# A change to a kernel

A Trainium2 kernel in raw Bass. Each change is traced through the code before it is run; then its result is given, and at the end why.

## The inputs

From the reference program:

~~~python
kernel_name = 'mk_xattn_seq_d1_seqx_r4_2f63df'
_drawn_inputs = setup_inputs
def setup_inputs(seed: int=0):
    np.random.seed(seed)
    _w = jnp.asarray
    def _rec_inputs():
        import jax
        import jax.numpy as jnp
        _rk = jax.random.key(seed)
        x = -0.0003929 + 0.9999 * jax.random.normal(jax.random.fold_in(_rk, 1), (8, 512, 256), jnp.float32)
        _lenS = 512 - jax.random.randint(jax.random.fold_in(_rk, 7), (8,), 0, max(1, 512 // 4) + 1, jnp.int32)
        _lenS2 = 512 - jax.random.randint(jax.random.fold_in(_rk, 8), (8,), 0, max(1, 512 // 4) + 1, jnp.int32)
        _ctx_1024P = jax.random.normal(jax.random.fold_in(_rk, 11), (8, 16, 256), jnp.float32)
        _ctx_1024c = jax.random.dirichlet(jax.random.fold_in(_rk, 511), 0.3 * jnp.ones((16,), jnp.float32), (8, 512))
        _ctx_1024t = jnp.einsum('bsk,bkd->bsd', _ctx_1024c, _ctx_1024P)
        _ctx_1024t = _ctx_1024t * jax.lax.rsqrt(jnp.mean(jnp.square(_ctx_1024t)) + 1e-12) * 0.953939
        ctx_1024 = 0.000227908 + 0.99994 * (_ctx_1024t + 0.3 * jax.random.normal(jax.random.fold_in(_rk, 611), (8, 512, 256), jnp.float32))
        itok_BxS_0_255 = jax.random.randint(jax.random.fold_in(_rk, 12), (8, 512), 0, 64, jnp.int32)
        return (x, ctx_1024, itok_BxS_0_255)
    x, ctx_1024, itok_BxS_0_255 = _rec_inputs()
    def _L0_xattn_setup():
        import jax, jax.numpy as jnp
        import numpy as np
        import math
        EPS_RMS = 1.1920929e-07
        EPS_DEN = 1e-06
        def rmsnorm(x, gamma):
            ms = jnp.mean(x * x, axis=-1, keepdims=True)
            return x * jax.lax.rsqrt(ms + EPS_RMS) * gamma
        key = jax.random.key(seed)
        ks = jax.random.split(key, 8)
        B, T, K, D = (4, 1024, 64, 256)
        x_tokens = jax.random.normal(ks[0], (B, T, D), dtype=jnp.float32)
        ctx = jax.random.normal(ks[1], (B, K, D), dtype=jnp.float32)
        idx = jnp.sort(jax.random.randint(ks[2], (B, T), 0, K), axis=-1)
        s = 1.0 / math.sqrt(D)
        Wq = jax.random.normal(ks[3], (D, D), dtype=jnp.float32) * s
        Wk = jax.random.normal(ks[4], (D, D), dtype=jnp.float32) * s
        Wv = jax.random.normal(ks[5], (D, D), dtype=jnp.float32) * s
        Wo = jax.random.normal(ks[6], (D, D), dtype=jnp.float32) * s
        return {'x_tokens': x_tokens, 'ctx': ctx, 'ctx_index_per_token': idx, 'gamma_q': jnp.ones((D,), jnp.float32), 'gamma_kv': jnp.ones((D,), jnp.float32), 'Wq': Wq, 'Wk': Wk, 'Wv': Wv, 'Wo': Wo}
    _L0_xattn_all = _L0_xattn_setup()
    _L0_xattn_in = {k: v for k, v in _L0_xattn_all.items() if k in ('gamma_q', 'gamma_kv', 'Wq', 'Wk', 'Wv', 'Wo')}
    del _L0_xattn_all
    return {'x': x, 'ctx_1024': ctx_1024, 'itok_BxS_0_255': itok_BxS_0_255, 'L0_xattn_gamma_q': _L0_xattn_in['gamma_q'], 'L0_xattn_gamma_kv': _L0_xattn_in['gamma_kv'], 'L0_xattn_Wq': _L0_xattn_in['Wq'], 'L0_xattn_Wk': _L0_xattn_in['Wk'], 'L0_xattn_Wv': _L0_xattn_in['Wv'], 'L0_xattn_Wo': _L0_xattn_in['Wo']}
def setup_inputs(seed=0):
    import zlib
    import numpy as np
    out = dict(_drawn_inputs(seed))
    spreads = {'L0_xattn_gamma_q': (1.0, 0.2), 'L0_xattn_gamma_kv': (1.0, 0.2)}
    factors = {}
    for name, (base, spread) in spreads.items():
        noise = np.random.default_rng([zlib.crc32(name.encode()), seed]).standard_normal(out[name].shape)
        drawn = base * np.exp(spread * noise) if base else spread * noise
        out[name] = jnp.asarray(drawn.astype(out[name].dtype))
    for name, factor in factors.items():
        out[name] = (out[name] * factor).astype(out[name].dtype)
    return out
~~~

## The kernel

This version passes the check below. Parts that the changes do not touch are left out, as marked.

~~~python
from contextlib import ExitStack
import concourse.bass as bass
from concourse import mybir
F32 = mybir.dt.float32
F32R = mybir.dt.float32r
I32 = mybir.dt.int32
ALU = mybir.AluOpType
ACT = mybir.ActivationFunctionType
AX = mybir.AxisListType
B, S, D, H = 8, 512, 256, 16
HD = D // H
P = 128
KC = D // P
TPB = S // P
NT = B * TPB
NP = NT // 2
WIN = 3
BLK = 64
ROWS = BLK + WIN - 1
# ... lines 20 to 22 left out
SQ_SCALE = (HD * EPS_DEN / D) ** 0.5
DEN_LEAST = HD * EPS_DEN * EPS_RMS
AHEAD = 2
# ... lines 26 to 39 left out
    for sem, n in waits:
        eng.wait_ge(sem, n)
def over_batches(eng, body, alone=1):
    for b in range(alone):
        body(b)
    with eng.Fori(alone, B - AHEAD) as b:
        body(b)
    for b in range(B - AHEAD, B):
        body(b)
GROUPS = ((0,), (1,), (2, 3), (4, 5), (6, 7))
# ... lines 50 to 55 stand in the diff
            return stack.enter_context(nc.sbuf_tensor(name, shape, dt))
        def pb(name, shape):
            return stack.enter_context(nc.psum_tensor(name, shape, F32))
        def sem(name):
            return stack.enter_context(nc.semaphore(name))
        wq_hl = sb("wq_hl", [P, 2, KC, D], F32R)
        wkv_hl = sb("wkv_hl", [P, 2, KC, 2 * D], F32R)
        wo_hl = sb("wo_hl", [P, 2, KC, D], F32R)
        gamma_sb = sb("gamma_sb", [P, 2, KC])
        gq_sb = gamma_sb[:, 0, :]
# ... lines 66 to 89 left out
        x_sb = sb("x_sb", [P, NT, D])
# ... lines 91 to 124 left out
        score = sb("score", [P, 2, 2 * WIN * H])
        w_raw = sb("w_raw", [P, 2 * WIN * H])
        den = sb("den", [P, 2, H])
        den_max = sb("den_max", [P, 2, H])
        den_inv = sb("den_inv", [P, 2, H])
        w_sb = sb("w_sb", [P, 2, 2 * WIN * H])
        v_sb = sb("v_sb", [P, 2, 2 * WIN * D])
        wv = sb("wv", [P, 2, 2 * WIN * D])
        aT_hl = sb("aT_hl", [P, 2, 2, 2, KC, P], F32R)
        o_sb = sb("o_sb", [P, 2, 2 * D])
# ... lines 135 to 138 left out
        w_tile = by_tile(w_sb)
        v_tile = by_tile(v_sb)
        wv_tile = by_tile(wv)
        o_tile = by_tile(o_sb)
        spread_i32 = wv[:, 0, 0:S].bitcast(I32)
        wo_raw = wv[:, 1, 0:KC * D].rearrange("p (k n) -> p k n", k=KC)
        wq_raw = v_tile[:, TPB - 1, 0:KC * D].rearrange("p (k n) -> p k n", k=KC)
        wkv_raw = o_sb[:, :, :].rearrange("p t d -> p (t d)").rearrange("p (k n) -> p k n", k=KC)
# ... lines 147 to 156 left out
        a_ps = pb("a_ps", [P, 512])
        o_ps = pb("o_ps", [P, 512])
# ... lines 159 to 161 left out
        first_keys = (a_ps[:, 0:D], o_ps[:, 0:D], kv_ps[:, 0:D])
        first_values = (v_ps[:, 0, 0:D], v_ps[:, 1, 0:D], a_ps[:, D:2 * D])
        shifted_ps = q_ps[:, 384:384 + WIN]
        last_banks = (a_ps, v_ps[:, 0, :])
        rect_ps = q_ps[:, 0:2 * WIN * H]
        den_ps = q_ps[:, 128:128 + 2 * H].rearrange("p (t h) -> p t h", t=2)
        inv_ps = q_ps[:, 192:192 + 2 * H].rearrange("p (t h) -> p t h", t=2)
# ... lines 169 to 178 left out
        norm_ps = [bank[0:rows, at:at + 2 * B].rearrange("r (n u) -> r n u", n=2)
                   for bank, rows, at in ((q_ps, ROWS, 256), (o_ps, P, 256))]
# ... lines 181 to 251 left out
        rectified = sem("rectified")
        squared = sem("squared")
        summed = sem("summed")
        bounded = sem("bounded")
        inverted = sem("inverted")
        pair_w = sem("pair_w")
        pair_wv = sem("pair_wv")
        pair_aT = sem("pair_aT")
        pair_ahigh = sem("pair_ahigh")
        pair_asplit = sem("pair_asplit")
# ... lines 262 to 267 stand in the diff
        last_ahigh = [sem(f"last_ahigh{s}") for s in range(2)]
        last_asplit = [sem(f"last_asplit{s}") for s in range(2)]
        last_o = [sem(f"last_o{s}") for s in range(2)]
        prior_res = sem("prior_res")
        last_res = [sem(f"last_res{s}") for s in range(2)]
        xT_high = sem("xT_high")
        xT_split = sem("xT_split")
        idx_loaded = sem("idx_loaded")
        ctx_squared = sem("ctx_squared")
        onehot_ready = sem("onehot_ready")
# ... lines 278 to 297 left out
        x_batch = x_sb[:, :, :].rearrange("p (b i) d -> p b i d", i=TPB)
        def weigh_tile(engine, i):
            return engine.tensor_tensor(
                wv_tile[:, i % 2, :].rearrange("p (a d) -> p a d", d=HD), v_tile[:, i, :].rearrange("p (a d) -> p a d", d=HD),
                w_tile[:, i, :].unsqueeze(2).to_broadcast([P, WIN * H, HD]), ALU.mult)
        def a_bank(t):
            return (a_ps, q_ps)[t % 2]
        def o_bank(t):
            return (o_ps, kv_ps)[t % 2]
# ... lines 307 to 322 left out
        def _(sp):
# ... lines 324 to 338 left out
            sp.dma_start(cT[:, AHEAD:B, :],
                         ctx_cols[AHEAD:B, 1].rearrange("b p k r -> p b (k r)")).then_inc(ctx_loaded, 16)
            sp.dma_start(wo_raw[:, :, :], wo).then_inc(wo_here, 16)
            def place_table(u, slot):
                dst = table[:, slot, :, :]
                for j in range(WIN):
                    sp.dma_start(dst[0:BLK, j, :].bitcast(F32), kv_hi[j:j + BLK, :].bitcast(F32)).then_inc(table_loaded, 16)
                sp.wait_ge(lo_ready, u + 1)
                for j in range(WIN):
                    sp.dma_start(dst[BLK:P, j, :].bitcast(F32), kv_lo[j:j + BLK, :].bitcast(F32)).then_inc(table_loaded, 16)
# ... lines 349 to 354 stand in the diff
                    sp.wait_ge(cols_split, g + 1)
                    load_columns(g + 2)
                def place_rows(b, n, src, half, here):
                    at = BLK * (b % 2) if n > 1 else 0
                    for j in range(WIN):
                        if n == 1:
                            to, frm = slice(half, half + BLK), slice(j, j + BLK)
                        else:
                            first, end = (1, BLK) if j == 0 else (0, BLK) if j == 1 else (0, BLK - 1)
                            to, frm = slice(half + first, half + end), slice(at + first + j - 1, at + end + j - 1)
                        sp.dma_start(table[to, b, j, :].bitcast(F32), src[frm, :].bitcast(F32)).then_inc(here, 16)
# ... lines 366 to 399 left out
                sp.dma_start(out[B - 1][:, 0:2, :], x_sb[:, NT - 4:NT - 2, :]).then_inc(stored, 16)
                sp.wait_ge(last_res[1], 1)
                sp.dma_start(out[B - 1][:, 3:4, :], x_sb[:, NT - 1:NT, :]).then_inc(stored, 16)
# ... lines 403 to 450 left out
        def _(pool):
# ... lines 452 to 458 left out
            for j in range(WIN):
                last = nc.gpsimd.affine_select(out=shift[:, j, :].rearrange("p (h r) -> p h r", h=2),
# ... lines 461 to 463 left out
            last.then_inc(shift_ready, 1)
# ... lines 465 to 470 left out
            def near():
                def square_contexts():
                    pool.wait_ge(ctx_first, 16)
                    pool.wait_ge(ctx_loaded, 16)
                    for n in range(AHEAD, EDGE):
                        last = nc.gpsimd.tensor_tensor(two_columns(two_sq[:, n - AHEAD]), two_contexts(n), two_contexts(n),
                                                       ALU.mult)
                    last.then_inc(cT_squared, 1)
                    edges = edge_columns.unsqueeze(2).to_broadcast([P, KC, P // B, B])
                    nc.gpsimd.tensor_tensor(edge_sq[:, :, :].rearrange("p k (n u) -> p k n u", u=B), edges, edges,
                                            ALU.mult).then_inc(cT_squared, 1)
                def columns_low(g):
                    pool.wait_ge(cols_high, g + 1)
                    nc.gpsimd.tensor_tensor(xT_hl[:, g % 2, 1].rearrange("p s k t -> p (s k t)"),
                                            xT[:, g % 2].rearrange("p s k t -> p (s k t)"),
                                            xT_hl[:, g % 2, 0].rearrange("p s k t -> p (s k t)").bitcast(F32),
                                            ALU.subtract).then_inc(cols_split, 1)
                def weigh(g):
                    pool.wait_ge(tile_v_copied, 2 * g + 2)
                    if g >= 2:
                        pool.wait_ge(pair_aT, g - 1)
                    pool.wait_ge(pair_w, g + 1)
# ... lines 493 to 499 stand in the diff
                        pool.wait_ge(tile_v_copied, NT - 2)
                        pool.wait_ge(pair_aT, NP - 3)
                        pool.wait_ge(pair_w, NP - 1)
                    return nc.gpsimd.tensor_tensor(
                        wv[:, 0, s * n:(s + 1) * n].rearrange("p (a d) -> p a d", d=HD),
                        v_sb[:, 0, s * n:(s + 1) * n].rearrange("p (a d) -> p a d", d=HD),
                        w_sb[:, 0, s * WIN * H:(s + 1) * WIN * H].unsqueeze(2).to_broadcast([P, WIN * H, HD]), ALU.mult)
                def weigh_last():
                    n = WIN * D
                    pool.wait_ge(tile_v_copied, NT - 1)
                    pool.wait_ge(pair_aT, NP - 2)
                    pool.wait_ge(pair_w, NP)
                    nc.gpsimd.tensor_tensor(
                        wv[:, 1, 0:n].rearrange("p (a d) -> p a d", d=HD),
                        v_sb[:, 1, 0:n].rearrange("p (a d) -> p a d", d=HD),
                        w_sb[:, 1, 0:WIN * H].unsqueeze(2).to_broadcast([P, WIN * H, HD]),
# ... lines 516 to 523 stand in the diff
                split_wo()
                for g in range(NP):
                    if g + 2 < NP:
                        columns_low(g + 2)
                    if g == NP - 1:
                        weigh_prior(0).then_inc(prior_wv, 1)
# ... lines 530 to 535 stand in the diff
                residual(NP - 3)
            def other():
                def split_columns(t, i):
                    pool.wait_ge(xT_high, t + 1)
                    nc.gpsimd.tensor_tensor(xT_hl[:, i // 2, 1, i % 2], xT[:, i // 2, i % 2],
                                            xT_hl[:, i // 2, 0, i % 2].bitcast(F32), ALU.subtract).then_inc(xT_split, 1)
                def residual(t, i):
                    pool.wait_ge(o_copied, t + 1)
                    nc.gpsimd.tensor_tensor(x_sb[:, t, :], o_tile[:, i % TPB, :], x_sb[:, t, :], ALU.add).then_inc(res_ready, 1)
                split_columns(0, 0)
# ... lines 546 to 568 left out
        def _(act):
# ... lines 570 to 574 left out
            def ctx_sqrt(g, slots, rows=ROWS):
                act.wait_ge(ctx_var, g + 1)
                nc.scalar.activation(c_root_all[0:rows, slots], c_var_all[0:rows, slots], ACT.Sqrt).then_inc(ctx_root, 1)
            def wkv_hi(k):
                act.wait_ge(wkv_here[k], 16)
                act.wait_ge(gamma_here, 16)
                nc.scalar.activation(wkv_hl[:, 0, k, :], wkv_raw[:, k, :], ACT.Copy,
                                     scale=gkv_sb[:, k:k + 1]).then_inc(wkv_high, 1)
            def wq_hi():
                act.wait_ge(wq_here, 16)
                for k in range(KC):
                    last = nc.scalar.activation(wq_hl[:, 0, k, :], wq_raw[:, k, :], ACT.Copy, scale=gq_sb[:, k:k + 1])
                last.then_inc(wq_high, 1)
            def near():
                def context_high(u):
                    if u == 1:
                        nc.scalar.activation(cT_hl[:, 0, :, :].rearrange("p k r -> p (k r)"), cT[:, u, :],
                                             ACT.Copy).then_inc(cT_high, 1)
# ... lines 593 to 596 left out
                    nc.scalar.activation(two_columns(cT_two[:, 0]), two_contexts(u), ACT.Copy).then_inc(cT_high, 1)
                def edge_columns_high():
                    act.wait_ge(ctx_first, 16)
                    act.wait_ge(ctx_loaded, 16)
                    nc.scalar.activation(edge_hl[:, 0, :, :], edge_columns, ACT.Copy).then_inc(edge_high, 1)
                def edge_rows_high():
                    act.wait_ge(edge_done, 1)
                    act.wait_ge(ctx_rms, 2)
                    nc.scalar.activation(edge_hi, edge_ps, ACT.Copy, scale=c_rms_all[0:B, EDGE:EDGE + 1]).then_inc(
                        edge_hi_ready, 1)
                def context_root_square(g, slots, rows=ROWS):
                    act.wait_ge(rms_step, 4 * g + 1)
                    nc.scalar.activation(norm_ps[g][:, 0, 0:slots.stop - slots.start], c_r0_all[0:rows, slots],
                                         ACT.Square).then_inc(rms_step, 1)
                def kv_high(u):
# ... lines 612 to 616 left out
                    rows = ROWS if u == 1 else P
                    nc.scalar.activation(kv_hi[0:rows, :], kv_ps[0:rows, :], ACT.Copy,
                                         scale=c_rms_all[0:rows, u:u + 1]).then_inc(hi_ready, 1)
                def first_columns_high(j):
                    act.wait_ge(ctx_first, 16)
                    nc.scalar.activation(first_hl[:, 0, j, :, :].rearrange("p k (h r) -> p k h r", h=2),
                                         first_cT[:, :, j:j + BLK].unsqueeze(2).to_broadcast([P, KC, 2, BLK]),
                                         ACT.Copy).then_inc(first_cT_high, 1)
                def first_keys_high(j):
                    act.wait_ge(first_k_ready, j + 1)
                    act.wait_ge(first_rms_ready, 1)
                    nc.scalar.activation(table[:, 0, j, 0:D], first_keys[j], ACT.Copy,
                                         scale=first_rms[:, j:j + 1]).then_inc(first_k_high, 1)
                def first_values_high(j):
                    act.wait_ge(*((kv_ready, 1) if j == WIN - 1 else (first_v_ready, j + 1)))
                    nc.scalar.activation(table[:, 0, j, D:2 * D], first_values[j], ACT.Copy,
                                         scale=first_rms[:, j:j + 1]).then_inc(
                        hi_ready if j == WIN - 1 else first_v_high, 1)
                def columns_high(g):
# ... lines 636 to 638 left out
                    nc.scalar.activation(xT_hl[:, g % 2, 0].rearrange("p s k t -> p (s k t)"),
                                         xT[:, g % 2].rearrange("p s k t -> p (s k t)"), ACT.Copy).then_inc(cols_high, 1)
# ... lines 641 to 646 left out
                def query_copy(g):
# ... lines 648 to 650 left out
                    nc.scalar.activation(q_sb[:, g % 2, :], q_ps[:, :], ACT.Copy).then_inc(pair_q, 1)
# ... lines 652 to 660 left out
                def values_copy(g, s):
                    n = WIN * D
                    act.wait_ge(tile_v, 2 * g + s + 1)
                    if g >= 2:
                        act.wait_ge(pair_wv, g - 1)
                    nc.scalar.activation(v_sb[:, g % 2, s * n:(s + 1) * n], v_win[:, 0:n], ACT.Copy).then_inc(tile_v_copied, 1)
                def square_tokens(g, s):
# ... lines 668 to 673 left out
                    nc.scalar.activation(x_sq[:, :], x_sb[:, t, :], ACT.Square, scale=SQ_SCALE,
                                         accum_out=x_ss[:, g % 2, s:s + 1]).then_inc(x_squared, 1)
                def attention_high(g, bank=a_ps):
                    act.wait_ge(pair_aT, g + 1)
                    if g >= 2:
                        act.wait_ge(pair_o, g - 1)
                    nc.scalar.activation(aT_hl[:, g % 2, 0].rearrange("p s k t -> p (s k t)"), bank[:, :],
                                         ACT.Copy).then_inc(pair_ahigh, 1)
                def attention_high_last(s):
                    act.wait_ge(last_aT[s], 1)
                    act.wait_ge(pair_o, NP - 2)
                    nc.scalar.activation(aT_hl[:, 1, 0, s].rearrange("p k t -> p (k t)"), k_ps[:, s, 0:D],
                                         ACT.Copy).then_inc(last_ahigh[s], 1)
                def copy_out(g):
# ... lines 688 to 694 stand in the diff
                        act.wait_ge(spread_done, b - 1)
                    nc.scalar.activation(spread_st[:, b % 2, :], spread_row[:, :], ACT.Copy,
                                         scale=batch_is[:, b:b + 1]).then_inc(spread_st_ready, 1)
                act.wait_ge(ctx_first, 16)
                nc.scalar.activation(cT_sq[:, 0:AHEAD, :, :].rearrange("p u k r -> p (u k r)"),
                                     cT[:, 0:AHEAD, :].rearrange("p u n -> p (u n)"), ACT.Square).then_inc(cT_squared, 1)
                for j in range(WIN):
                    first_columns_high(j)
                wkv_hi(0)
                ctx_sqrt(0, slice(0, AHEAD))
# ... lines 705 to 728 left out
                columns_high(3)
                make_onehot(1)
                values_copy(0, 1)
                square_tokens(1, 0)
                ctx_sqrt(1, slice(AHEAD, EDGE + 1), P)
                query_copy(2)
                values_copy(1, 0)
                square_tokens(1, 1)
                rectify(1)
                context_root_square(1, slice(AHEAD, EDGE + 1), P)
# ... lines 739 to 747 stand in the diff
                spread_columns(2)
                query_copy(3)
                square_tokens(2, 1)
                rectify(2)
                for g in range(3, NP):
                    copy_out(g - 3)
                    if g + 2 < NP:
                        columns_high(g + 2)
                    values_copy(g, 0)
                    square_tokens(g, 0)
                    attention_high(g - 2)
# ... lines 759 to 773 left out
                attention_high(NP - 2, kv_ps)
# ... lines 775 to 778 left out
                act.dma_start(out[B - 1][:, 2:3, :], x_sb[:, NT - 2:NT - 1, :]).then_inc(stored, 16)
            def other():
                def ctx_square(u, slot, loads):
# ... lines 782 to 784 left out
                    nc.scalar.activation(c_sq[:, :], c_rows[0:ROWS, slot, :], ACT.Square,
                                         accum_out=c_ss[:, slot:slot + 1]).then_inc(ctx_squared, 1)
                def ctx_high(u, slot):
                    if not is_first(u):
                        act.wait_ge(kv_ready, u)
                    nc.scalar.activation(cT_hl[:, 0, :, :].rearrange("p k r -> p (k r)"), cT[:, slot, :],
                                         ACT.Copy).then_inc(cT_high, 1)
                def kv_high(g, u, slot):
# ... lines 793 to 796 left out
                    nc.scalar.activation(kv_hi[0:ROWS, :], kv_ps[0:ROWS, :], ACT.Copy,
                                         scale=c_rms[:, slot:slot + 1]).then_inc(hi_ready, 1)
                def columns_high(t, i, loads):
                    act.wait_ge(xT_loaded[i // 2], loads)
                    nc.scalar.activation(xT_hl[:, i // 2, 0, i % 2], xT[:, i // 2, i % 2], ACT.Copy).then_inc(xT_high, 1)
                def attention_high(t, i, bank=a_ps):
                    act.wait_ge(aT_ready, t + 1)
                    nc.scalar.activation(aT_hl[:, 0, 0, i % 2].rearrange("p k t -> p (k t)"), bank[:, 0:D],
                                         ACT.Copy).then_inc(aT_high, 1)
                def copy_out(t, i):
                    act.wait_ge(o_ready, t + 1)
                    nc.scalar.activation(o_tile[:, i % TPB, :], o_ps[:, 0:D], ACT.Copy).then_inc(o_copied, 1)
# ... lines 809 to 813 left out
                def square_tokens(b, i):
# ... lines 815 to 821 left out
                    nc.scalar.activation(x_sq[:, :], x_sb[:, t, :], ACT.Square, scale=SQ_SCALE,
                                         accum_out=x_ss[:, i // 2, i % 2:i % 2 + 1]).then_inc(x_squared, 1)
                def body(b):
# ... lines 825 to 830 left out
                    for i in range(TPB):
                        t = TPB * b + i
                        if not is_first(b):
                            attention_high(t - LAG, i)
# ... lines 835 to 837 left out
                        nc.scalar.activation(q_tile[:, i % 2, :], q_ps[:, 0:D], ACT.Copy).then_inc(q_copied, 1)
# ... lines 839 to 848 left out
                        nc.scalar.activation(v_tile[:, i, :], v_win[:, 0:WIN * D], ACT.Copy).then_inc(v_copied, 1)
# ... lines 850 to 854 left out
                for t in range(NT - LAG, NT):
                    attention_high(t, t, a_bank(t))
            either(act, near, other)
        @block.vector
        def _(dve):
# ... lines 860 to 873 left out
            nc.vector.tensor_scalar(minus_row[:, :], row_and[:, :], -1.0, None, ALU.mult)
# ... lines 875 to 878 left out
            nc.vector.tensor_scalar(slope[:, :], group_of[:, :], 2.0, None, ALU.mult).then_inc(spread_step, 1)
            nc.vector.tensor_scalar(offset[:, :], group_of[:, :], 1.0, -1.0, ALU.mult, ALU.add).then_inc(spread_step, 1)
            dve.wait_ge(col_ready, 2)
            nc.vector.tensor_scalar(batch_i32[:, :], batch_i32[:, :], 31, None, ALU.bitwise_and).then_inc(spread_step, 1)
            nc.vector.scalar_tensor_tensor(one_less[:, :], row_of[:, :], minus_row[:, :], ones[:, 0:1], ALU.mult,
                                           ALU.add).then_inc(spread_step, 1)
            dve.wait_ge(spread_step, 4)
            nc.vector.tensor_scalar(batch_is[:, :], batch_i32[:, :], 0.0, None, ALU.is_equal).then_inc(spread_step, 1)
            for u in range(2):
                last = nc.vector.tensor_scalar(spread_row[:, u * BLK:(u + 1) * BLK], col_i32[:, :], slope[:, :],
                                               offset[:, :], ALU.mult, ALU.add)
            last.then_inc(spread_step, 1)
            def ctx_variance(g, slots, sums, rows=ROWS):
                if not is_first(g):
                    dve.wait_ge(ctx_rms, g)
                nc.vector.tensor_scalar(c_var_all[0:rows, slots], sums, 1.0 / D, EPS_RMS, ALU.mult, ALU.add).then_inc(ctx_var, 1)
            def wkv_low(k):
                dve.wait_ge(wkv_high, k + 1)
                nc.vector.scalar_tensor_tensor(wkv_hl[:, 1, k, :], wkv_raw[:, k, :], gkv_sb[:, k:k + 1],
                                               wkv_hl[:, 0, k, :].bitcast(F32), ALU.mult, ALU.subtract).then_inc(wkv_split, 1)
            def wq_low(k):
                dve.wait_ge(wq_high, 1)
                nc.vector.scalar_tensor_tensor(wq_hl[:, 1, k, :], wq_raw[:, k, :], gq_sb[:, k:k + 1],
                                               wq_hl[:, 0, k, :].bitcast(F32), ALU.mult, ALU.subtract).then_inc(wq_split, 1)
            def context_low(u, slot):
                dve.wait_ge(cT_high, u)
                nc.vector.tensor_tensor(cT_hl[:, 1, :, :].rearrange("p k r -> p (k r)"), cT[:, slot, :],
                                        cT_hl[:, 0, :, :].rearrange("p k r -> p (k r)").bitcast(F32),
                                        ALU.subtract).then_inc(cT_split, 1)
            def kv_low(u, slot):
                dve.wait_ge(hi_ready, u + 1)
                nc.vector.scalar_tensor_tensor(kv_lo[0:ROWS, :], kv_ps[0:ROWS, :], c_rms[:, :].unsqueeze(2)[:, slot, :],
                                               kv_hi[0:ROWS, :].bitcast(F32), ALU.mult, ALU.subtract).then_inc(lo_ready, 1)
            def near():
                def first_columns_low(j):
                    dve.wait_ge(first_cT_high, j + 1)
                    nc.vector.tensor_tensor(
                        first_hl[:, 1, j, :, :].rearrange("p k (h r) -> p k h r", h=2),
                        first_cT[:, :, j:j + BLK].unsqueeze(2).to_broadcast([P, KC, 2, BLK]),
                        first_hl[:, 0, j, :, :].rearrange("p k (h r) -> p k h r", h=2).bitcast(F32),
                        ALU.subtract).then_inc(first_cT_split, 1)
                def first_keys_low(j):
                    dve.wait_ge(first_k_high, j + 1)
                    nc.vector.scalar_tensor_tensor(
                        table[BLK:P, 0, j, 0:D], first_keys[j][BLK:P, :], first_rms[BLK:P, j:j + 1],
                        table[BLK:P, 0, j, 0:D].bitcast(F32), ALU.mult, ALU.subtract).then_inc(first_k_low, 1)
                def first_values_low(j):
                    dve.wait_ge(*((hi_ready, 1) if j == WIN - 1 else (first_v_high, j + 1)))
                    return nc.vector.scalar_tensor_tensor(
                        table[BLK:P, 0, j, D:2 * D], first_values[j][BLK:P, :], first_rms[BLK:P, j:j + 1],
                        table[BLK:P, 0, j, D:2 * D].bitcast(F32), ALU.mult, ALU.subtract)
# ... lines 930 to 933 left out
                def rows_low(n):
                    dve.wait_ge(hi_ready, n + 1)
                    nc.vector.scalar_tensor_tensor(kv_lo[:, :], kv_ps[:, :], c_rms_all[:, n:n + 1], kv_hi[:, :].bitcast(F32),
                                                   ALU.mult, ALU.subtract).then_inc(lo_ready, 1)
# ... lines 938 to 941 left out
                def edge_rows_low():
                    dve.wait_ge(edge_hi_ready, 1)
                    nc.vector.scalar_tensor_tensor(edge_lo, edge_ps, c_rms_all[0:B, EDGE:EDGE + 1], edge_hi.bitcast(F32),
                                                   ALU.mult, ALU.subtract).then_inc(edge_lo_ready, 1)
                def ctx_norms(g, slots, rows):
                    square_of, fix = (norm_ps[g][:, n, 0:slots.stop - slots.start] for n in range(2))
                    def guess():
                        dve.wait_ge(ctx_root, g + 1)
                        nc.vector.reciprocal(c_r0_all[0:rows, slots], c_root_all[0:rows, slots]).then_inc(rms_step, 1)
                    def near_one():
                        dve.wait_ge(rms_step, 4 * g + 2)
                        nc.vector.tensor_tensor(c_vr_all[0:rows, slots], square_of, c_var_all[0:rows, slots], ALU.mult).then_inc(rms_step, 1)
                    def correction():
                        dve.wait_ge(rms_step, 4 * g + 3)
                        nc.vector.tensor_scalar(fix, c_vr_all[0:rows, slots], -0.5, 1.5, ALU.mult, ALU.add).then_inc(rms_step, 1)
                    def corrected():
                        dve.wait_ge(rms_step, 4 * g + 4)
                        nc.vector.tensor_tensor(c_rms_all[0:rows, slots], c_r0_all[0:rows, slots], fix, ALU.mult).then_inc(ctx_rms, 1)
                    return guess, near_one, correction, corrected
                def sums(g):
                    dve.wait_ge(squared, g + 1)
                    nc.vector.tensor_reduce(den_ps, w_raw[:, :].rearrange("p (t j h) -> p t h j", t=2, j=WIN),
                                            AX.X, ALU.add).then_inc(summed, 1)
                def bound(g):
                    dve.wait_ge(summed, g + 1)
                    dve.wait_ge(x_squared, 2 * g + 2)
                    nc.vector.scalar_tensor_tensor(den_max[:, :, :], x_ss[:, g % 2, :].unsqueeze(2).to_broadcast([P, 2, H]),
                                                   DEN_LEAST, den_ps, ALU.add, ALU.max).then_inc(bounded, 1)
# ... lines 970 to 972 left out
                def normalize(g):
                    dve.wait_ge(inverted, g + 1)
                    if g >= 2:
                        dve.wait_ge(pair_wv, g - 1)
                    nc.vector.tensor_tensor(
                        w_sb[:, g % 2, :].rearrange("p (t j h) -> p t j h", t=2, j=WIN),
                        w_raw[:, :].rearrange("p (t j h) -> p t j h", t=2, j=WIN),
                        inv_ps.unsqueeze(2).to_broadcast([P, 2, WIN, H]), ALU.mult).then_inc(pair_w, 1)
                def product(g, s):
# ... lines 982 to 985 left out
                    nc.vector.tensor_tensor(
                        prod[:, s, :].rearrange("p (j d) -> p j d", j=WIN),
                        k_win[:, 0:WIN * D].rearrange("p (j d) -> p j d", j=WIN),
                        q_sb[:, g % 2, s * D:(s + 1) * D].unsqueeze(1).to_broadcast([P, WIN, D]),
                        ALU.mult).then_inc(tile_prod, 1)
                def reduce(g):
                    dve.wait_ge(tile_prod, 2 * g + 2)
                    nc.vector.tensor_reduce(score[:, g % 2, :],
                                            prod[:, :, :].rearrange("p s n -> p (s n)").rearrange("p (a d) -> p a d", d=HD),
                                            AX.X, ALU.add).then_inc(scored, 1)
                def reduce_tile(g, s):
                    dve.wait_ge(tile_prod, 2 * g + s + 1)
                    n = WIN * H
                    return nc.vector.tensor_reduce(score[:, g % 2, s * n:(s + 1) * n],
                                                   prod[:, s, :].rearrange("p (a d) -> p a d", d=HD), AX.X, ALU.add)
                def attention_low(g, bank=a_ps):
# ... lines 1002 to 1008 left out
                                            aT_hl[:, 1, 0, s].rearrange("p k t -> p (k t)").bitcast(F32),
                                            ALU.subtract).then_inc(last_asplit[s], 1)
                def weigh_last():
                    n = WIN * D
                    dve.wait_ge(tile_v, NT)
                    dve.wait_ge(pair_aT, NP - 2)
                    dve.wait_ge(pair_w, NP)
                    nc.vector.tensor_tensor(
                        wv[:, 1, n:2 * n].rearrange("p (a d) -> p a d", d=HD),
# ... lines 1018 to 1023 stand in the diff
                    nc.vector.tensor_tensor(rows, o_ps[:, :], rows, ALU.add).then_inc(prior_res, 1)
                def residual_last(s):
                    t = NT - 2 + s
                    dve.wait_ge(last_o[s], 1)
                    nc.vector.tensor_tensor(x_sb[:, t, :], last_banks[s][:, 0:D], x_sb[:, t, :],
                                            ALU.add).then_inc(last_res[s], 1)
                def spread_rows():
                    dve.wait_ge(spread_here, 32)
                    dve.wait_ge(spread_zero, 1)
                    nc.vector.scalar_tensor_tensor(spread_mv[0:B, :], spread_i32[0:B, :], 1.0, spread_i32[0:B, :],
                                                   ALU.mult, ALU.mult).then_inc(spread_ready, 1)
# ... lines 1035 to 1076 left out
                ctx_variance(1, slice(AHEAD, EDGE + 1), o_ps[:, AHEAD:EDGE + 1], P)
                reduce(1)
                norms[0]()
                product(2, 0)
                for step in norms[1:]:
                    step()
                weights(1)
                edge_rows_low()
                product(2, 1)
                attention_low(0)
                reduce(2)
                context_step(2)
                for g in range(3, NP - 1):
# ... lines 1090 to 1095 stand in the diff
                    if u is not None:
                        context_step(u)
                product(NP - 1, 0)
                sums(NP - 2)
                bound(NP - 2)
                invert(NP - 2)
                normalize(NP - 2)
                reduce_tile(NP - 1, 0)
                product(NP - 1, 1)
                reduce_tile(NP - 1, 1).then_inc(scored, 1)
# ... lines 1106 to 1117 left out
            def other():
                def ctx_norms(g, slots):
# ... lines 1120 to 1122 left out
                    def its_square():
                        dve.wait_ge(rms_step, 4 * g + 1)
                        nc.vector.tensor_tensor(c_r0sq[:, slots], c_r0[:, slots], c_r0[:, slots], ALU.mult).then_inc(rms_step, 1)
                    def near_one():
                        dve.wait_ge(rms_step, 4 * g + 2)
                        nc.vector.tensor_tensor(c_vr[:, slots], c_r0sq[:, slots], c_var[:, slots], ALU.mult).then_inc(rms_step, 1)
                    def correction():
                        dve.wait_ge(rms_step, 4 * g + 3)
                        nc.vector.tensor_scalar(c_fix[:, slots], c_vr[:, slots], -0.5, 1.5, ALU.mult, ALU.add).then_inc(rms_step, 1)
                    def corrected():
                        dve.wait_ge(rms_step, 4 * g + 4)
                        nc.vector.tensor_tensor(c_rms[:, slots], c_r0[:, slots], c_fix[:, slots], ALU.mult).then_inc(ctx_rms, 1)
                    return guess, its_square, near_one, correction, corrected
                def make_onehots(t, t_in):
                    if not is_first(t):
                        dve.wait_ge(v_ready, t)
                    for c, blk in enumerate(BLOCKS):
                        last = nc.vector.tensor_scalar(onehot[:, c, :], idx_tiles[:, t_in, :], float(BLK * blk), row_of[:, :],
                                                       ALU.subtract, ALU.is_equal)
                    last.then_inc(onehot_ready, 1)
                def attention_low(t, i, bank=a_ps):
# ... lines 1144 to 1147 left out
                def residual(t):
                    dve.wait_ge(o_ready, t + 1)
                    nc.vector.tensor_tensor(x_sb[:, t, :], o_bank(t)[:, 0:D], x_sb[:, t, :], ALU.add).then_inc(end_ready, 1)
                def weights(b, i):
# ... lines 1152 to 1156 left out
                    def square():
                        dve.wait_ge(score_ready, t)
                        nc.vector.scalar_tensor_tensor(raw, score_tile[:, both, :], 0.0, score_tile[:, both, :],
                                                       ALU.max, ALU.mult).then_inc(squared_ready, 1)
                    def sums():
                        dve.wait_ge(squared_ready, pair + 1)
                        nc.vector.tensor_reduce(den[:, :, :], raw.rearrange("p t (j h) -> p t h j", j=WIN),
                                                AX.X, ALU.add).then_inc(den_step, 1)
                    def bound():
                        dve.wait_ge(den_step, 3 * pair + 1)
                        dve.wait_ge(x_squared, t)
                        nc.vector.scalar_tensor_tensor(den_max[:, :, :], x_ss[:, at // 2, :].unsqueeze(2).to_broadcast([P, 2, H]),
                                                       DEN_LEAST, den[:, :, :], ALU.add, ALU.max).then_inc(den_step, 1)
# ... lines 1170 to 1172 left out
                    def normalize():
                        dve.wait_ge(den_step, 3 * pair + 3)
                        nc.vector.tensor_tensor(
                            w_tile[:, both, :].rearrange("p t (j h) -> p t j h", j=WIN),
                            raw.rearrange("p t (j h) -> p t j h", j=WIN),
                            den_inv[:, :, :].unsqueeze(2).to_broadcast([P, 2, WIN, H]), ALU.mult).then_inc(w_ready, 1)
# ... lines 1179 to 1184 left out
                def body(b):
# ... lines 1186 to 1194 left out
                    for i in range(TPB):
# ... lines 1196 to 1208 left out
                        nc.vector.tensor_tensor(
                            prod[:, i % 2, :].rearrange("p (j d) -> p j d", j=WIN),
                            k_win[:, 0:WIN * D].rearrange("p (j d) -> p j d", j=WIN),
                            q_tile[:, i % 2, :].unsqueeze(1).to_broadcast([P, WIN, D]), ALU.mult).then_inc(prod_ready, 1)
                        steps[4]()
                        dve.wait_ge(prod_ready, t + 1)
                        nc.vector.tensor_reduce(score_tile[:, i, :], prod[:, i % 2, :].rearrange("p (a d) -> p a d", d=HD),
                                                AX.X, ALU.add).then_inc(score_ready, 1)
# ... lines 1217 to 1232 left out
        def _(pe):
# ... lines 1234 to 1241 left out
            def project(to, columns, weights_hl, which=range(len(PARTS))):
                for n in which:
                    x, y = PARTS[n]
                    for k in range(KC):
                        last = nc.tensor.matmul(to, columns[:, x, k, :], weights_hl[:, y, k, :],
                                                start=(n == 0 and k == 0), stop=(n == len(PARTS) - 1 and k == KC - 1))
                return last
            def near():
                def sum_squares(first, end, group, bank, n):
                    pe.wait_ge(cT_squared, group + 1)
                    for u in range(first, end):
                        for k in range(KC):
                            last = nc.tensor.matmul(bank[0:ROWS, u * n:(u + 1) * n], cT_sq[:, u, k, :], ones[:, 0:n],
                                                    start=(k == 0), stop=(k == KC - 1))
                    last.then_inc(squares_summed, 1)
                def sum_group_squares():
                    pe.wait_ge(cT_squared, 3)
                    for n in range(AHEAD, EDGE + 1):
                        for k in range(KC):
                            cols = edge_sq[:, k, :] if n == EDGE else two_sq[:, n - AHEAD, k, :]
                            last = nc.tensor.matmul(o_ps[:, n:n + 1], cols, ones[:, 0:1], start=(k == 0), stop=(k == KC - 1))
                    last.then_inc(squares_summed, 1)
# ... lines 1264 to 1267 left out
                def first_products(to, j, at, which):
                    for n in which:
                        x, y = PARTS[n]
                        for k in range(KC):
                            last = nc.tensor.matmul(to, first_hl[:, x, j, k, :], wkv_hl[:, y, k, at:at + D],
                                                    start=(n == 0 and k == 0),
                                                    stop=(n == len(PARTS) - 1 and k == KC - 1))
                    return last
# ... lines 1276 to 1283 left out
                def kv_project(u):
                    pe.wait_ge(cT_split, u)
                    if u == 1:
                        last = project(kv_ps[0:ROWS, :], cT_hl, wkv_hl)
                    else:
# ... lines 1289 to 1292 left out
                        last = project(kv_ps[:, :], cT_two, wkv_hl)
                    last.then_inc(kv_ready, 1)
                def query(g):
# ... lines 1296 to 1300 left out
                    for s in range(2):
                        last = project(q_ps[:, s * D:(s + 1) * D], xT_hl[:, g % 2, :, s], wq_hl)
                    last.then_inc(q_done, 1)
                def gather(b, i, to, at, done):
                    for j in range(WIN):
                        last = nc.tensor.matmul(to[:, j * D:(j + 1) * D], onehot_near[:, b % 2, i * P:(i + 1) * P],
                                                table[:, b, j, at:at + D], start=True, stop=True)
                    last.then_inc(done, 1)
# ... lines 1309 to 1315 left out
                        else:
                            pe.wait_ge(table_here[b - 1], 32 * WIN)
                        if b == 2:
                            pe.wait_ge(rows_zeroed, 32)
                            pe.wait_ge(edge_here, 32)
                    if t > 0:
                        pe.wait_ge(tile_prod, t)
                    gather(b, i, k_win, 0, tile_k)
                def values(g, s):
                    t = 2 * g + s
# ... lines 1326 to 1335 stand in the diff
                    return last
                def transpose_prior():
                    for s in range(2):
                        pe.wait_ge(*((prior_wv, 1) if s == 0 else (pair_wv, NP - 1)))
                        last = transpose_tile(kv_ps[:, s * D:(s + 1) * D], 0, s)
                    last.then_inc(pair_aT, 1)
                def transpose_sum(g):
                    pe.wait_ge(pair_wv, g + 1)
# ... lines 1344 to 1355 stand in the diff
                sum_squares(0, AHEAD, 0, k_win, 1)
                keep_warm(3, v_win)
                pe.wait_ge(wkv_high, KC)
                for j in range(WIN):
                    pe.wait_ge(first_cT_split, j + 1)
                    first_products(first_keys[j], j, 0, [0, 1])
                pe.wait_ge(wkv_split, KC)
                for j in range(WIN):
                    first_products(first_keys[j], j, 0, [2]).then_inc(first_k_ready, 1)
                pe.wait_ge(ctx_rms, 1)
                pe.wait_ge(shift_ready, 1)
                for j in range(WIN):
                    last = nc.tensor.matmul(shifted_ps[:, j:j + 1], shift[0:ROWS, j, :], c_rms[:, 0:1], start=True, stop=True)
                last.then_inc(shifted, 1)
# ... lines 1370 to 1429 left out
            def other():
                def gather(i, to, at, done):
                    for j in range(WIN):
                        for c in range(NBLK):
                            last = nc.tensor.matmul(to[:, j * D:(j + 1) * D], onehot[:, c, :], table[:, c, j, at:at + D],
                                                    start=(c == 0), stop=(c == NBLK - 1))
                    last.then_inc(done, 1)
                def transpose_sum(t, i, to=a_ps):
# ... lines 1438 to 1443 left out
                    for k in range(KC):
                        for j in range(WIN):
                            last = nc.tensor.matmul(to[:, k * P:(k + 1) * P],
                                                    wv_tile[:, i % 2, j * D + k * P:j * D + (k + 1) * P],
                                                    ident[:, :], start=(j == 0), stop=(j == WIN - 1), is_transpose=True)
                    last.then_inc(aT_ready, 1)
                def project_out(t, i, to=o_ps):
# ... lines 1451 to 1453 left out
                    project(to[:, 0:D], aT_hl[:, 0, :, i % 2], wo_hl).then_inc(o_ready, 1)
# ... lines 1455 to 1493 left out
def kernel(x, ctx_1024, itok_BxS_0_255, L0_xattn_gamma_q, L0_xattn_gamma_kv, L0_xattn_Wq, L0_xattn_Wk, L0_xattn_Wv,
# ... lines 1495 to 1499 left out
    wq, wk, wv, wo = (np.asarray(w) for w in (L0_xattn_Wq, L0_xattn_Wk, L0_xattn_Wv, L0_xattn_Wo))
# ... lines 1501 to 1510 left out
    arrays = {
        "x_rows": x_rows, "x_cols": x_cols, "ctx_rows": blocks, "ctx_cols": ctx_cols, "idx_cols": idx_cols,
        "idx_all": idx.reshape(P, NT), "gammas": np.stack([gq, gkv]).reshape(2, KC, P).transpose(2, 0, 1),
        "wq": chunked(wq.T), "wkv": chunked(np.concatenate([wk.T, wv.T], axis=1)), "wo": chunked(wo.T),
# ... lines 1515 to 1522 left out
~~~

## The check

Each version is built for the chip and then run in the instruction-level simulator with its race detector on. The run must end, and the outputs must be finite and agree with the reference within bounds. A version can fail by a data race, a semaphore race, a deadlock, NaN or inf, wrong values, a read of memory that it has not written, or a refusal by the build. The simulator fills memory that was never written with NaN and refuses most reads of bytes that still belong to an earlier tile. The race detector takes semaphore waits and drains, with what follows from them, as order. Queue order serves between TensorE's matmuls and transposes, except in the row-tile case below; on another engine it does not order a compute instruction's write after an earlier compute instruction's read, whatever the distance. It also counts as data races, when nothing orders them, two engines on one PSUM bank and 32-partition quadrant, reads included; two matmuls from different row tiles of one tiling mode into one bank and quadrant; and two Pool instructions in which different Q7 cores both read or both write the same 16 partitions, the cores being counted from each operand's start partition. A wait on an engine's compute instruction covers its earlier compute instructions. Most reads of SBUF or PSUM bytes last written under another tensor's name are refused, padding included.

## Change 1, to the kernel above

~~~diff
--- before.py
+++ after.py
@@ -50,6 +50,10 @@
 EDGE = len(GROUPS)
 def made_in(g):
     return {0: 1, 2: 2, 4: 3, 8: 4}.get(g)
+def shares(g):
+    return g < NP - 4
+def adds(g):
+    return g < NP - 3
 def window_attention(nc, x_rows, x_cols, ctx_rows, ctx_cols, idx_cols, idx_all, gammas, wq, wkv, wo, out):
     with ExitStack() as stack:
         def sb(name, shape, dt=F32):
@@ -262,6 +266,8 @@
         pair_o = sem("pair_o")
         pair_copied = sem("pair_copied")
         pair_res = sem("pair_res")
+        weighed = sem("weighed")
+        half_res = sem("half_res")
         prior_wv = sem("prior_wv")
         last_wv = [sem(f"last_wv{s}") for s in range(2)]
         last_aT = [sem(f"last_aT{s}") for s in range(2)]
@@ -349,6 +355,8 @@
             def near():
                 def store(g):
                     sp.wait_ge(pair_res, g + 1)
+                    if shares(g):
+                        sp.wait_ge(half_res, g + 1)
                     sp.dma_start(out[g // 2][:, 2 * (g % 2):2 * (g % 2) + 2, :],
                                  x_sb[:, 2 * g:2 * g + 2, :]).then_inc(stored, 16)
                 for g in range(2):
@@ -493,7 +501,12 @@
                     nc.gpsimd.tensor_tensor(
                         wv[:, g % 2, :].rearrange("p (a d) -> p a d", d=HD),
                         v_sb[:, g % 2, :].rearrange("p (a d) -> p a d", d=HD),
-                        w_sb[:, g % 2, :].unsqueeze(2).to_broadcast([P, 2 * WIN * H, HD]), ALU.mult).then_inc(pair_wv, 1)
+                        w_sb[:, g % 2, :].unsqueeze(2).to_broadcast([P, 2 * WIN * H, HD]),
+                        ALU.mult).then_inc(weighed if adds(g) else pair_wv, 1)
+                def add_windows(g):
+                    pool.wait_ge(weighed, g + 1)
+                    nc.gpsimd.tensor_tensor(wv[:, g % 2, 0:D], wv[:, g % 2, 0:D], wv[:, g % 2, D:2 * D],
+                                            ALU.add).then_inc(pair_wv, 1)
                 def weigh_prior(s):
                     n = WIN * D
                     if s == 0:
@@ -516,8 +529,9 @@
                         ALU.mult).then_inc(last_wv[0], 1)
                 def residual(g):
                     pool.wait_ge(pair_copied, g + 1)
-                    rows = x_sb[:, 2 * g:2 * g + 2, :].rearrange("p i d -> p (i d)")
-                    nc.gpsimd.tensor_tensor(rows, o_sb[:, g % 2, :], rows, ALU.add).then_inc(pair_res, 1)
+                    n = 1 if shares(g) else 2
+                    rows = x_sb[:, 2 * g:2 * g + n, :].rearrange("p i d -> p (i d)")
+                    nc.gpsimd.tensor_tensor(rows, o_sb[:, g % 2, 0:n * D], rows, ALU.add).then_inc(pair_res, 1)
                 columns_low(0)
                 square_contexts()
                 columns_low(1)
@@ -530,6 +544,8 @@
                         weigh_prior(1).then_inc(pair_wv, 1)
                     elif g >= 1:
                         weigh(g - 1)
+                        if adds(g - 1):
+                            add_windows(g - 1)
                     if g >= 3:
                         residual(g - 3)
                 weigh_last()
@@ -688,7 +704,8 @@
                     act.wait_ge(pair_o, g + 1)
                     if g >= 2:
                         act.wait_ge(pair_res, g - 1)
-                    nc.scalar.activation(o_sb[:, g % 2, :], o_ps[:, :], ACT.Copy).then_inc(pair_copied, 1)
+                    n = D if shares(g) else 2 * D
+                    nc.scalar.activation(o_sb[:, g % 2, 0:n], o_ps[:, 0:n], ACT.Copy).then_inc(pair_copied, 1)
                 def spread_columns(b):
                     act.wait_ge(spread_step, 6)
                     if b >= 2:
@@ -739,9 +756,9 @@
                 edge_rows_high()
                 values_copy(1, 1)
                 columns_high(4)
+                attention_high(0)
                 values_copy(2, 0)
                 square_tokens(2, 0)
-                attention_high(0)
                 kv_high(2)
                 context_high(3)
                 values_copy(2, 1)
@@ -1018,6 +1035,10 @@
                         v_win[:, 0:n].rearrange("p (a d) -> p a d", d=HD),
                         w_sb[:, 1, WIN * H:2 * WIN * H].unsqueeze(2).to_broadcast([P, WIN * H, HD]),
                         ALU.mult).then_inc(last_wv[1], 1)
+                def residual_half(g):
+                    dve.wait_ge(pair_copied, g + 1)
+                    nc.vector.tensor_tensor(x_sb[:, 2 * g + 1, :], o_ps[:, D:2 * D], x_sb[:, 2 * g + 1, :],
+                                            ALU.add).then_inc(half_res, 1)
                 def residual_prior():
                     rows = x_sb[:, NT - 4:NT - 2, :].rearrange("p i d -> p (i d)")
                     dve.wait_ge(pair_o, NP - 1)
@@ -1090,6 +1111,8 @@
                     product(g, 0)
                     weights(g - 1)
                     product(g, 1)
+                    if shares(g - 3):
+                        residual_half(g - 3)
                     attention_low(g - 2)
                     reduce(g)
                     u = made_in(g)
@@ -1326,10 +1349,10 @@
                     if t > 0:
                         pe.wait_ge(tile_v_copied, t)
                     gather(t // TPB, t % TPB, v_win, D, tile_v)
-                def transpose_tile(to, slot, s):
+                def transpose_tile(to, slot, s, windows=range(WIN)):
                     at = s * WIN * D
                     for k in range(KC):
-                        for j in range(WIN):
+                        for j in windows:
                             last = nc.tensor.matmul(to[:, k * P:(k + 1) * P],
                                                     wv[:, slot, at + j * D + k * P:at + j * D + (k + 1) * P],
                                                     ident[:, :], start=(j == 0), stop=(j == WIN - 1), is_transpose=True)
@@ -1344,12 +1367,15 @@
                     if g >= 1:
                         pe.wait_ge(pair_asplit, g)
                     for s in range(2):
-                        last = transpose_tile(a_ps[:, s * D:(s + 1) * D], g % 2, s)
+                        windows = (0, 2) if adds(g) and s == 0 else range(WIN)
+                        last = transpose_tile(a_ps[:, s * D:(s + 1) * D], g % 2, s, windows)
                     last.then_inc(pair_aT, 1)
                 def project_out(g):
                     pe.wait_ge(pair_asplit, g + 1)
                     if g >= 1:
                         pe.wait_ge(pair_copied, g)
+                        if shares(g - 1):
+                            pe.wait_ge(half_res, g)
                     for s in range(2):
                         last = project(o_ps[:, s * D:(s + 1) * D], aT_hl[:, g % 2, :, s], wo_hl)
                     last.then_inc(pair_o, 1)
~~~

### Trace

1. The diff, hunk by hunk.
- `shares(g)`: g < 12, and `adds(g)`: g < 13, since NT = 32 and NP = 16.
- New semaphores `weighed` and `half_res`.
- SP `store`: one more wait, on `half_res`.
- Pool `weigh`: increments `weighed` instead of `pair_wv` for g < 13. New `add_windows` works in place on `wv[:, g % 2, 0:D]`.
- Pool `residual`: covers one tile for g < 12. The Pool loop calls `add_windows(g - 1)`.
- ACT `copy_out`: copies half of `o_ps` for g < 12. `attention_high(0)` moves ahead of `values_copy(2, 0)`.
- DVE: new `residual_half` reads `o_ps[:, D:2 * D]`, updates `x_sb[:, 2 * g + 1, :]`, and is called in the loop for g = 3..14.
- PE: `transpose_tile` takes `windows`; `transpose_sum` passes (0, 2) for s = 0; `project_out` waits on `half_res`.

2. The count of `pair_wv`. The Pool loop calls `weigh(g - 1)` for g = 1..14, so pairs 0..13. Pairs 0..12 increment `weighed`, and `add_windows` then adds 13 to `pair_wv`. `weigh(13)` has `adds(13)` false and makes it 14, and `weigh_prior(1)` makes it 15. `transpose_sum(g)` waits for g+1, and `transpose_prior` waits for `(pair_wv, NP - 1)` = 15. The totals match. All increments come from Pool in queue order, and `weigh(13)` also waits for `pair_aT` 12, so no wait can be met by a wrong increment.

3. Is `add_windows` ordered with its neighbours? It waits `weighed` g+1 for its own `weigh(g)`, which the Trainium skill's GPSIMD page asks for only where cores cross; here each core stays in its own partitions. Output and first input are the same bytes element for element, and D:2D is disjoint. The next writer of the slot, `weigh(g+2)`, has `pool.wait_ge(pair_aT, g - 1)` with its own g, which means the transposes of the slot's earlier pair ended, and those waited for `pair_wv`. For slot 0 at the end, `weigh_prior(0)` waits `pair_aT` 13, so pair 12 is finished. SBUF operands suit Pool.

4. Do readers of `pair_wv` still mean the right thing? `values_copy(g, s)` waits g-1 before overwriting `v_sb`, and `normalize(g)` does likewise for `w_sb`. Count g-1 now arrives after `add_windows(g-2)`, which itself waited for `weigh(g-2)`. The wait is later than before, never earlier.

5. Does the sum stay right? For s = 0, `at` is 0, so j = 0 reads window 0, now holding window 0 plus window 1, and j = 2 reads the third. `start=(j == 0)` and `stop=(j == WIN - 1)` still fire at 0 and 2. Tile s = 1 keeps all three, and `add_windows` does not touch its bytes at 3D and beyond. Pairs 13 and up use `range(WIN)` without an add. `transpose_prior` uses the default. Each window is counted once.

6. Bank `o_ps`. For pair 0: `project_out(0)` writes both halves, `pair_o` is 1; `copy_out(0)` reads 0:256 and sets `pair_copied` 1; `residual_half(0)` waits `pair_copied` 1, then reads 256:512 and sets `half_res` 1. ACT and DVE therefore do not share the bank at once. `project_out(1)` waits `pair_copied` 1 and `half_res` 1. For pair 11, `project_out(12)` waits `half_res` 12, from DVE's trip g = 14. `project_out(13)` has `shares(12)` false, and `copy_out(12)` takes all 512 columns. The early users (`first_keys[1]`, `norm_ps[1]`, `ctx_variance(1)`) precede `attention_low(0)` on DVE, which `project_out(0)` waits for through `pair_asplit`. One PSUM tensor input is legal for VectorE.

7. `x_sb`. Pool updates tile 2g, DVE tile 2g+1, which are disjoint. The earlier ACT read in `square_tokens(g, 1)` precedes `copy_out(g)` on ACT, and a wait on the latter covers it. `store(g)` waits both `pair_res` g+1 and `half_res` g+1. Pairs 12 and 13 get n = 2 from Pool, pairs 14 and 15 get DVE's `residual_prior` and `residual_last`. All 32 tiles get one addition. `o_sb` reuse is guarded by `pair_res` g-1, unchanged, since only Pool reads the copied half.

8. Can `residual_half` close a cycle? On DVE's trip g it waits for `copy_out(g - 3)`. The next DVE instruction, `attention_low(g - 2)`, needs `attention_high(g - 2)`, which stands after `copy_out(g - 3)` on ACT. So DVE already had to wait for that copy. In reverse, `project_out(g)` waits `residual_half(g - 1)`, but it also waits `pair_asplit` g+1, from `attention_low(g)`, which DVE issues right after `residual_half(g - 1)` in trip g+2. Neither wait adds a dependency that was not implied.

9. Can the moved `attention_high(0)` hang ACT? It waits `pair_aT` 1, thus `transpose_sum(0)`, thus `pair_wv` 1, thus `weigh(0)` and `add_windows(0)`. Pool reaches these after `columns_low(3)`, which needs `cols_high` 4; `columns_high(3)` is earlier on ACT. `tile_v_copied` 2 comes from `values_copy(0, 1)`, also earlier. For `pair_w` 1, ACT has just passed `edge_rows_high()`, whose `ctx_rms` 2 puts DVE beyond the second norms; `weights(0)` is presumably among the unseen lines before that, since `weights(1)` follows the norms.

10. The remaining link is PE's order. `values(2, 1)` waits `tile_v_copied` 5, from `values_copy(2, 0)`, which now follows `attention_high(0)`. If PE issued `transpose_sum(0)` after `values(2, 1)`, PE and ACT would wait on each other. If it comes before or right after `values(2, 0)`, there is no cycle, because `values(2, 0)` needs only `tile_v_copied` 4 from `values_copy(1, 1)`, earlier on ACT. PE's sequence lies in lines 1370 to 1429, left out. The steady ACT loop puts `attention_high(g - 2)` straight after the first `values_copy(g, 0)` and `square_tokens(g, 0)`, which suits a transposition beside the first tile's gather; nothing printed shows the cycle.

11. For the moved write itself: `aT_hl` slot 0 has its first reader in `attention_low(0)` and `project_out(0)`, both later by semaphore. `a_ps` is rewritten by `transpose_sum(1)` only after `pair_asplit` 1.

12. Weighing. Races, counts and sums close. The riskiest new access is DVE's read of `o_ps[:, D:2 * D]`, closed by `dve.wait_ge(pair_copied, g + 1)` on one side and `pe.wait_ge(half_res, g)` on the other. The one open risk is a deadlock from the moved `attention_high(0)` against PE's unseen order. The forecast is that the version passes.

Verdict before the run: it passes the check (chance of passing: 82 in 100).

### Result

The version passed the check. It also gave the right result on a Trainium2 chip.

## Why change 1 passed

A near version failed with a data race:

~~~text
PsumBankConflict: PSUM bank conflict (core 0): DVE READ(o_ps) and the earlier Activation READ(o_ps) both use PSUM bank 6, partitions 0-31, and nothing orders them: the earlier instruction is Activation instruction #63 and engine DVE is only synchronized with Activation instructions through #62.
Prior Instruction I-1329 : ACT Activation wait:S[pair_o]>=1 out=[dt.float32@o_sb_set:[[1024, 128], [1, 256]]] in=[dt.float32@o_ps_set:[[512, 128], [1, 256]], 0, 1, 0] func=ActivationFunctionType.Copy  update:S[pair_copied]++1
[cut]
~~~

From that version to this one:

~~~diff
--- before.py
+++ after.py
@@ -1037,5 +1037,5 @@
                         ALU.mult).then_inc(last_wv[1], 1)
                 def residual_half(g):
-                    dve.wait_ge(pair_o, g + 1)
+                    dve.wait_ge(pair_copied, g + 1)
                     nc.vector.tensor_tensor(x_sb[:, 2 * g + 1, :], o_ps[:, D:2 * D], x_sb[:, 2 * g + 1, :],
                                             ALU.add).then_inc(half_res, 1)
~~~

The place that could most easily break is the bank of `o_ps`. After `project_out(g)`, ACT's `copy_out(g)` reads columns 0:256 and DVE's new `residual_half(g)` reads columns 256:512 of one 2 KiB bank.

The deciding rule is in the check and in the Trainium skill's PSUM page: two engines may not be in one bank and 32-partition quadrant at once, and the page counts two reads at disjoint columns as a collision too. `dve.wait_ge(pair_copied, g + 1)` keeps the reads apart, because ACT's copy increments `pair_copied` when it completes. `pe.wait_ge(half_res, g)` holds the next projection back until DVE has read.

The near version waited on `pair_o`, the same semaphore that releases ACT's copy. The matmul was then ordered before both readers and nothing ordered the readers. Its message names DVE READ(o_ps) against Activation READ(o_ps) in bank 6, the Activation instruction being the copy with `update:S[pair_copied]++1`. The rest also agrees: `pair_wv` receives 13 + 1 + 1 = 15 increments, and every tile of `x_sb` gets one residual. The passing version also gave the right result on the chip; no chip run of the near version is shown.

The trace in hindsight. Step 6 decided the case: it named the wait on `pair_copied` and the wait on `half_res`, which step 12 quotes as the two sides guarding the bank, and the near version shows what losing the first costs. Step 10 rested on PE's order in left-out lines, and step 9 on a presumed place for `weights(0)`; the run ended, so the moved `attention_high(0)` closes no cycle with PE. Steps 2 and 5, on the count of 15 and on windows (0, 2), agree with the values that passed.

To carry over. When a second engine takes over half of a PSUM bank that another engine still reads, check that it waits on the other reader's completion and not only on the matmul that wrote the bank, even if the columns are disjoint. Check too that the next matmul into the bank waits for both readers.
